# A change to a kernel

A Trainium2 kernel in Tile for eight cores. Each change is traced through the code before it is run; then its result is given, and at the end why.

## The inputs

From the reference program:

~~~python
kernel_name = 'mk_hybrid_d1_jaxref_r8_5093e1'
~~~

The reference program's inputs, by name, type and shape, before any split over the cores:

~~~text
L0_attn_a_x: bfloat16 [8, 256, 128]
L0_attn_a_Win: bfloat16 [128, 512]
L0_attn_a_bin: bfloat16 [512]
L0_attn_a_Wx: bfloat16 [256, 40]
L0_attn_a_bx: bfloat16 [40]
L0_attn_a_Wdt: bfloat16 [8, 256]
L0_attn_a_bdt: bfloat16 [256]
L0_attn_a_A_log: bfloat16 [256, 16]
L0_attn_a_Dp: bfloat16 [256]
L0_attn_a_Wout: bfloat16 [256, 128]
L0_attn_a_bout: bfloat16 [128]
L0_attn_b_ternary_factor_u: bfloat16 [1024, 128]
L0_attn_b_ternary_factor_v: bfloat16 [1024, 128]
L0_ffn_Wp1: bfloat16 [128, 128]
L0_ffn_bp1: bfloat16 [128]
L0_ffn_Wp2: bfloat16 [128, 8]
L0_ffn_bp2: bfloat16 [8]
L0_ffn_W1: bfloat16 [8, 128, 256]
L0_ffn_b1: bfloat16 [8, 256]
L0_ffn_W2: bfloat16 [8, 256, 128]
L0_ffn_b2: bfloat16 [8, 128]
L0_ffn_Wo: bfloat16 [128, 128]
L0_ffn_bo: bfloat16 [128]
~~~

## The kernel

This version passes the check below.

~~~python
import concourse.bass as bass
import concourse.tile as tile
from concourse import mybir
AF = mybir.ActivationFunctionType
ALU = mybir.AluOpType
ET = mybir.EngineType
BF = mybir.dt.bfloat16
HF = mybir.dt.float16
F32 = mybir.dt.float32
U32 = mybir.dt.uint32
FL = "p a b -> p (a b)"
def input_shard_spec():
    return {"L0_attn_a_x": (("core_a", "core_b", "hbm"), None, None)}
def kernel(tc, ins, outs):
    nc = tc.nc
    W = {k.replace("L0_attn_a_", "a_").replace("L0_attn_b_", "b_").replace("L0_ffn_", "f_"): v for k, v in ins.items()}
    with (
        tc.sbuf_pool(name="const", bufs=1) as cp,
        tc.sbuf_pool(name="work", bufs=1) as wp,
        tc.psum_pool(name="psum", bufs=1) as pp,
        tc.tile_pool(name="dram", bufs=1, space=bass.MemoryType.DRAM) as dp,
    ):
        with tc.manual_schedule(engines={ET.PE, ET.Activation, ET.DVE, ET.Pool, ET.SP}):
            _body(tc, nc, W, outs[0], cp, wp, pp, dp)
def _body(tc, nc, W, out, cp, wp, pp, dp):
    V, S, G, T = nc.vector, nc.scalar, nc.gpsimd, nc.tensor
    def ct(shape, dt, name):
        return cp.tile(shape, dt, name=name)
    def wt(shape, dt, name, bufs=1):
        return wp.tile(shape, dt, name=name, tag=name, bufs=bufs)
    def bank(name, dt=F32, n=512):
        return pp.tile([128, n], dt, name=name, tag="w", bufs=3)
    def acc(name):
        return pp.tile([128, 512], F32, name=name, tag="acc", bufs=1)
    def big(name, dt=F32, n=1024):
        return pp.tile([128, n], dt, name=name, tag="F", bufs=2)
    def load(name, shape, src, eng=nc.sync):
        t = ct(shape, BF, name)
        eng.dma_start(out=t[:], in_=src)
        return t
    x0 = load("x0", [128, 2, 128], W["a_x"][0].rearrange("(p b) d -> p b d", b=2))
    win = load("win", [128, 512], W["a_Win"][:, :])
    binr = load("binr", [1, 512], W["a_bin"][None, :], S)
    wx = load("wx", [128, 2, 40], W["a_Wx"].rearrange("(k p) n -> p k n", p=128), S)
    bxr = load("bxr", [1, 40], W["a_bx"][None, :], S)
    wds = ct([65, 256], BF, "wds")
    G.memset(wds[:], 0.0)
    nc.sync.dma_start(out=wds[0:8, :], in_=W["a_Wdt"][:, :])
    nc.sync.dma_start(out=wds[32:40, :], in_=W["a_Wdt"][:, :])
    nc.sync.dma_start(out=wds[64:65, :], in_=W["a_bdt"][None, :])
    alog = load("alog", [128, 2, 16], W["a_A_log"].rearrange("(k p) n -> p k n", p=128))
    with nc.allow_non_contiguous_dma(reason="small column load"):
        dpar = load("dpar", [128, 2], W["a_Dp"].rearrange("(k p) -> p k", p=128))
    un = load("un", [128, 8, 128], W["b_ternary_factor_u"].rearrange("(k p) d -> p k d", p=128))
    vn = load("vn", [128, 8, 128], W["b_ternary_factor_v"].rearrange("(k p) d -> p k d", p=128))
    wout = load("wout", [128, 2, 128], W["a_Wout"].rearrange("(k p) n -> p k n", p=128))
    boutr = load("boutr", [1, 2, 128], W["a_bout"][None, None, :].broadcast_to([1, 2, 128]))
    idf = ct([128, 128], F32, "idf")
    G.memset(idf[:], 0.0)
    G.affine_select(out=idf[:], in_=idf[:], compare_op=ALU.not_equal, fill=1.0, base=0, pattern=[[-1, 128]], channel_multiplier=1)
    S.preload_act_table_set("exp_and_others")
    ones = ct([1, 256], BF, "ones")
    V.memset(ones[:], 1.0)
    idb = ct([128, 128], BF, "idb")
    V.tensor_copy(out=idb[:], in_=idf[:])
    mhalf = ct([128, 3], F32, "mhalf")
    V.memset(mhalf[:], -0.5)
    ones32 = ct([1, 256], F32, "ones32")
    V.memset(ones32[:], 1.0)
    onec = ct([128, 1], HF, "onec")
    V.memset(onec[:], 1.0)
    idh = ct([128, 128], HF, "idh")
    V.tensor_copy(out=idh[:], in_=idf[:])
    dps = wt([65, 256], HF, "dps")
    V.memset(dps[:], 0.0)
    V.memset(dps[64:65, :], 1.0)
    zrow = ct([1, 257], BF, "zrow")
    G.memset(zrow[:], 0.0)
    lomat = ct([128, 2, 128], BF, "lomat")
    G.memset(lomat[:], 0.0)
    avg = ct([128, 128], F32, "avg")
    G.memset(avg[:], 1.0 / 128)
    da = wt([128, 2, 16, 256], F32, "da")
    def warm(n):
        ps = bank("warm")
        for _ in range(n):
            T.matmul(ps[:, :256], lhsT=idb[:], rhs=idb[:, None, :].broadcast_to([128, 2, 128]), start=True, stop=True)
    warm(12)
    G.memset(da[:, :, :, 0:1], 0.0)
    def rstd(rs, n):
        G.tensor_tensor(out=rs[:, :n], in0=rs[:, :n], in1=mhalf[:, :n], op=ALU.pow)
    def eps(out, var):
        V.tensor_scalar(out=out, in0=var, scalar1=1e-5, scalar2=None, op0=ALU.add)
    def ln_stats(xt, more=None, mid=None):
        st = wt([128, 2, 6], F32, "st")
        mv = wt([128, 2, 2], F32, "mv")
        rs = wt([128, 3], F32, "rs")
        V.bn_stats(out=st[:, 1, :], in_=xt[:, 1, :])
        if mid is not None:
            more = mid()
        V.bn_stats(out=st[:, 0, :], in_=xt[:, 0, :])
        for b in (1, 0):
            V.bn_aggr(out=mv[:, b, :], in_=st[:, b, :])
        if more is not None:
            eps(rs[:, 2:3], more)
        eps(rs[:, :2], mv[:, :, 1])
        rstd(rs, 2 if more is None else 3)
        return mv, rs
    def ln_apply(xt, xn, mv, rs):
        for b in (1, 0):
            V.tensor_scalar(out=xn[:, b, :], in0=xt[:, b, :], scalar1=mv[:, b, 0:1], scalar2=rs[:, b : b + 1], op0=ALU.subtract, op1=ALU.mult)
    xn = wt([128, 2, 128], F32, "xn1")
    ln_apply(x0, xn, *ln_stats(x0))
    wxh = ct([128, 2, 40], BF, "wxh")
    G.tensor_scalar(out=wxh[:], in0=wx[:], scalar1=0.5, scalar2=1.0, op0=ALU.mult, op1=ALU.mult)
    wxf = ct([128, 2, 16], F32, "wxf")
    G.tensor_scalar(out=wxf[:], in0=wx[:, :, 24:40], scalar1=0.5, scalar2=1.0, op0=ALU.mult, op1=ALU.mult)
    bxf = ct([1, 16], F32, "bxf")
    G.tensor_copy(out=bxf[:], in_=bxr[:, 24:40])
    dph = ct([128, 2], F32, "dph")
    G.tensor_scalar(out=dph[:], in0=dpar[:], scalar1=0.5, scalar2=1.0, op0=ALU.mult, op1=ALU.mult)
    xnT = wt([128, 256], HF, "xn1T")
    xnTv = xnT[:].rearrange("d (p b) -> d b p", b=2)
    xnlo = wt([128, 1], HF, "xn1lo")
    pt = big("pt")
    for b in (1, 0):
        T.transpose(out=pt[:, (1 - b) * 512 : (1 - b) * 512 + 128], in_=xn[:, b, :], identity=idf[:])
    V.tensor_copy(out=xnTv[:, 1, :], in_=pt[:, :128])
    S.copy(out=xnTv[:, 0, :], in_=pt[:, 512:640])
    xs_ps = [bank("xs_ps"), bank("xs_ps")]
    for k in range(2):
        T.matmul(xs_ps[k][:, :256], lhsT=binr[:, k * 128 : k * 128 + 128], rhs=ones[:], start=True, stop=False)
    xp_ps = bank("xp_ps")
    T.matmul(xp_ps[:40, :256], lhsT=bxr[:], rhs=ones[:], start=True, stop=False)
    z_ps = big("z_ps")
    V.tensor_tensor(out=xnlo[:], in0=pt[:, 127:128], in1=xnT[:, 255:256], op=ALU.subtract)
    th = wt([128, 2, 256], F32, "th")
    xs2 = wt([128, 2, 256], HF, "xs2")
    xsl = wt([128, 2], F32, "xsl")
    xslo = wt([128, 2], HF, "xslo")
    for k in range(2):
        T.matmul(xs_ps[k][:, :256], lhsT=win[:, k * 128 : k * 128 + 128], rhs=xnT[:], start=False, stop=False)
        T.matmul(xs_ps[k][:, 255:256], lhsT=win[:, k * 128 : k * 128 + 128], rhs=xnlo[:], start=False, stop=True)
    for k in range(2):
        c = 256 + k * 128
        T.matmul(z_ps[:, k * 512 : k * 512 + 256], lhsT=binr[:, c : c + 128], rhs=ones[:], start=True, stop=False)
        T.matmul(z_ps[:, k * 512 : k * 512 + 256], lhsT=win[:, c : c + 128], rhs=xnT[:], start=False, stop=False)
        T.matmul(z_ps[:, k * 512 + 255 : k * 512 + 256], lhsT=win[:, c : c + 128], rhs=xnlo[:], start=False, stop=True)
    zv = z_ps[:].rearrange("p (k c) -> p k c", k=2)[:, :, :256]
    z2 = wt([128, 2, 256], F32, "z2")
    zt = wt([128, 2, 256], F32, "zt")
    for k in range(2):
        S.activation(out=th[:, k, :], in_=xs_ps[k][:, :256], func=AF.Tanh, scale=0.5)
    aexp = ct([128, 2, 16], F32, "aexp")
    S.activation(out=aexp[:], in_=alog[:], func=AF.Exp)
    S.activation(out=zt[:], in_=zv, func=AF.Tanh, scale=0.5)
    S.preload_act_table_set("natural_log_exp_and_others")
    for k in range(2):
        V.scalar_tensor_tensor(out=xs2[:, k, :], in0=th[:, k, :], scalar=1.0, in1=xs_ps[k][:, :256], op0=ALU.add, op1=ALU.mult)
        V.scalar_tensor_tensor(out=xsl[:, k : k + 1], in0=th[:, k, 255:256], scalar=1.0, in1=xs_ps[k][:, 255:256], op0=ALU.add, op1=ALU.mult)
    V.tensor_tensor(out=xslo[:], in0=xsl[:], in1=xs2[:, :, 255], op=ALU.subtract)
    for k in range(2):
        T.matmul(xp_ps[:40, :256], lhsT=wxh[:, k, :], rhs=xs2[:, k, :], start=False, stop=False)
    for k in range(2):
        T.matmul(xp_ps[:40, 255:256], lhsT=wxh[:, k, :], rhs=xslo[:, k : k + 1], start=False, stop=(k == 1))
    bp = big("bp")
    T.matmul(bp[:, 0:32], lhsT=ones[:, :128], rhs=bxr[:, None, 8:24].broadcast_to([1, 2, 16]), start=True, stop=False)
    for b in range(2):
        for k in range(2):
            T.matmul(bp[:, b * 16 : b * 16 + 16], lhsT=xs2[:, k, b * 128 : (b + 1) * 128], rhs=wxh[:, k, 8:24], start=False, stop=(b == 1 and k == 1))
    V.tensor_copy(out=dps[0:8, :], in_=xp_ps[:8, :256])
    V.tensor_tensor(out=dps[32:40, :], in0=xp_ps[:8, :256], in1=dps[0:8, :], op=ALU.subtract)
    bt = wt([128, 32], F32, "bt")
    V.tensor_copy(out=bt[:], in_=bp[:, 0:32])
    xpT = wt([40, 256], HF, "xpT")
    S.copy(out=xpT[:], in_=xp_ps[:40, :256])
    cdr = dp.tile([16, 256], HF, name="cdr")
    nc.sync.dma_start(out=cdr[:], in_=xpT[24:40, :])
    cbc = wt([128, 16, 256], HF, "cbc")
    nc.sync.dma_start(out=cbc[:], in_=cdr[:][None, :, :].broadcast_to([128, 16, 256]))
    wp1 = load("wp1", [128, 128], W["f_Wp1"][:, :])
    wp2 = load("wp2", [128, 8], W["f_Wp2"][:, :])
    bp2r = load("bp2r", [1, 8], W["f_bp2"][None, :])
    w1 = load("w1", [128, 8, 256], W["f_W1"].rearrange("e h f -> h e f"))
    b1r = load("b1r", [1, 8, 256], W["f_b1"][None, :, :])
    w2 = load("w2", [128, 8, 2, 128], W["f_W2"].rearrange("e (k p) h -> p e k h", p=128))
    b2r = load("b2r", [1, 8, 128], W["f_b2"][None, :, :])
    wo = load("wo", [128, 128], W["f_Wo"][:, :])
    bor = load("bor", [1, 2, 128], W["f_bo"][None, None, :].broadcast_to([1, 2, 128]))
    cols = ct([128, 4], BF, "cols")
    with nc.allow_non_contiguous_dma(reason="small column load"):
        nc.sync.dma_start(out=cols[:, 0:1], in_=W["a_x"][0, 255, :][:, None])
        nc.sync.dma_start(out=cols[:, 1:2], in_=W["a_bout"][:, None])
        nc.sync.dma_start(out=cols[:, 2:3], in_=W["f_bo"][:, None])
        nc.sync.dma_start(out=cols[:, 3:4], in_=W["f_bp1"][:, None])
    delta = wt([128, 2, 256], F32, "delta")
    dx = wt([128, 2, 256], HF, "dx")
    dta = wt([128, 2, 256], F32, "dta")
    dxT = wt([128, 2, 256], HF, "dxT")
    warm(3)
    dt_ps = [bank("dt_ps"), bank("dt_ps")]
    for k in range(2):
        T.matmul(dt_ps[k][:, :256], lhsT=wds[:, k * 128 : (k + 1) * 128], rhs=dps[:], start=True, stop=True)
    T.matmul(bp[:, 512:528], lhsT=ones32[:, :128], rhs=bxf[:], start=True, stop=False)
    for k in range(2):
        T.matmul(bp[:, 512:528], lhsT=xsl[:, k : k + 1].broadcast_to([128, 128]), rhs=wxf[:, k, :], start=False, stop=(k == 1))
    clast = wt([128, 16], F32, "clast")
    aneg = ct([128, 2, 16], F32, "aneg")
    V.tensor_scalar(out=aneg[:], in0=aexp[:], scalar1=-1.0, scalar2=None, op0=ALU.mult)
    V.scalar_tensor_tensor(out=z2[:], in0=zt[:], scalar=1.0, in1=zv, op0=ALU.add, op1=ALU.mult)
    V.tensor_copy(out=clast[:], in_=bp[:, 512:528])
    dg = wt([128, 2, 16, 128], HF, "dg")
    def diag(n0, nn):
        for b in range(2):
            G.affine_select(
                out=dg[:, b, n0 : n0 + nn, :],
                in_=bt[:, b * 16 + n0 : b * 16 + n0 + nn, None].broadcast_to([128, nn, 128]),
                compare_op=ALU.is_equal, fill=0.0, base=0, pattern=[[0, nn], [-1, 128]], channel_multiplier=1,
            )
    diag(0, 2)
    diag(2, 2)
    dpd = ct([128, 2, 128], BF, "dpd")
    for k in range(2):
        G.affine_select(out=dpd[:, k, :], in_=dph[:, k : k + 1].broadcast_to([128, 128]), compare_op=ALU.is_equal, fill=0.0, base=0, pattern=[[-1, 128]], channel_multiplier=1)
    for g in range(1, 4):
        diag(g * 4, 4)
    def sp_act(k):
        S.activation(out=dta[:, k, :], in_=dt_ps[k][:, :256], func=AF.Abs)
        S.activation(out=dta[:, k, :], in_=dta[:, k, :], func=AF.Exp, scale=-1.0)
        S.activation(out=dta[:, k, :], in_=dta[:, k, :], func=AF.Ln, bias=1.0)
    def sp_dx(k):
        V.scalar_tensor_tensor(out=delta[:, k, :], in0=dt_ps[k][:, :256], scalar=0.0, in1=dta[:, k, :], op0=ALU.max, op1=ALU.add)
        V.tensor_tensor(out=dx[:, k, :], in0=xs2[:, k, :], in1=delta[:, k, :], op=ALU.mult)
    def sp_pool(k):
        rl = wt([128, 256], F32, "rl")
        S.activation(out=rl[:], in_=dt_ps[k][:, :256], func=AF.Relu)
        G.tensor_tensor(out=delta[:, k, :], in0=rl[:], in1=dta[:, k, :], op=ALU.add)
        G.tensor_tensor(out=dx[:, k, :], in0=xs2[:, k, :], in1=delta[:, k, :], op=ALU.mult)
    def sp_dxT(k):
        pt = bank("ptx", HF, 1024)
        for b in range(2):
            T.transpose(out=pt[:, b * 128 : (b + 1) * 128], in_=dx[:, k, b * 128 : (b + 1) * 128], identity=idh[:])
        V.tensor_scalar(out=dxT[:, :, k * 128 : (k + 1) * 128], in0=pt[:, 0:256].rearrange("p (a b) -> p a b", a=2), scalar1=0.5, scalar2=None, op0=ALU.mult)
    hs = wt([128, 2, 16, 256], F32, "hs")
    hc = wt([128, 2, 16, 256], BF, "hc")
    ysum = wt([128, 2], F32, "ysum")
    ysc = wt([128, 16], F32, "ysc")
    groups = [(0, 0, 2, 2), (0, 2, 2, 2), (0, 4, 4, 4), (0, 8, 4, 4), (0, 12, 4, 4), (1, 0, 4, 4), (1, 4, 4, 4), (1, 8, 4, 4), (1, 12, 3, 1), (1, 15, 1, 0)]
    Fs = {}
    def g_exp(i):
        k, g0, gn, _ = groups[i]
        for n in range(g0, g0 + gn):
            S.activation(out=da[:, k, n, 1:], in_=delta[:, k, 1:], func=AF.Exp, scale=aneg[:, k, n : n + 1])
    def g_dbx(i):
        k, g0, gn, _ = groups[i]
        Fs[i] = big("dbx")
        for j in range(gn):
            for b in range(2):
                T.matmul(Fs[i][:, j * 256 + b * 128 : j * 256 + b * 128 + 128], lhsT=dxT[:, b, k * 128 : (k + 1) * 128], rhs=dg[:, b, g0 + j, :], start=True, stop=True)
    def g_scan(i):
        k, g0, gn, _ = groups[i]
        gs = slice(g0, g0 + gn)
        V.tensor_tensor_scan(out=hs[:, k, gs, :].rearrange(FL), data0=da[:, k, gs, :].rearrange(FL), data1=Fs[i][:, : gn * 256], initial=0.0, op0=ALU.mult, op1=ALU.add)
    def g_hc(i):
        k, g0, gn, pn = groups[i]
        step = 2 if i == 7 else 4
        for a in range(g0, g0 + pn, step):
            e = min(a + step, g0 + pn)
            G.tensor_tensor(out=hc[:, k, a:e, :], in0=hs[:, k, a:e, :], in1=cbc[:, a:e, :], op=ALU.mult)
        if pn < gn:
            V.tensor_tensor(out=hc[:, k, g0 + pn : g0 + gn, :], in0=hs[:, k, g0 + pn : g0 + gn, :], in1=cbc[:, g0 + pn : g0 + gn, :], op=ALU.mult)
    def g_sum(i):
        k, g0, gn, pn = groups[i]
        ns = list(range(g0 + pn, g0 + gn)) + list(range(g0, g0 + pn))
        for n in ns:
            T.matmul(y_ps[k][:, :256], lhsT=idb[:], rhs=hc[:, k, n, :], start=False, stop=(i == 4 and n == ns[-1]))
    sp_act(0)
    sp_dx(0)
    g_exp(0)
    warm(6)
    sp_dxT(0)
    g_dbx(0)
    g_exp(1)
    g_dbx(1)
    y_ps = [acc("y_ps"), None]
    def y_init(k):
        if y_ps[k] is None:
            y_ps[k] = bank("y_ps")
        T.matmul(y_ps[k][:, :256], lhsT=dpd[:, k, :], rhs=xs2[:, k, :], start=True, stop=False)
    y_init(0)
    g_scan(0)
    g_exp(2)
    uT = ct([128, 1024], BF, "uT")
    vT = ct([128, 1024], BF, "vT")
    def uvt(src, dst):
        ps = bank("uvt", BF, 1024)
        for k in range(8):
            T.transpose(out=ps[:, k * 128 : (k + 1) * 128], in_=src[:, k, :], identity=idb[:])
        S.mul(out=dst[:], in_=ps[:], mul=1.0 / 32)
    wouth = ct([128, 2, 128], BF, "wouth")
    yz = wt([128, 2, 2, 128], BF, "yz")
    yl = wt([128, 2], F32, "yl")
    bout32 = ct([128, 1], F32, "bout32")
    jm = ct([128, 128], F32, "jm")
    G.tensor_scalar(out=jm[:], in0=idf[:], scalar1=1.0, scalar2=-1.0 / 128, op0=ALU.mult, op1=ALU.add)
    wp1f = ct([128, 128], F32, "wp1f")
    wp2f = ct([128, 8], F32, "wp2f")
    bp2f = ct([1, 8], F32, "bp2f")
    bos = ct([1, 2, 128], BF, "bos")
    pb = "d (p b) -> d b p"
    def last_sum(k):
        V.tensor_tensor_reduce(out=ysc[:], in0=hs[:, k, :, 255], in1=clast[:], scale=1.0, scalar=0.0, op0=ALU.mult, op1=ALU.add, accum_out=ysum[:, k : k + 1])
        V.scalar_tensor_tensor(out=yl[:, k : k + 1], in0=xsl[:, k : k + 1], scalar=dph[:, k : k + 1], in1=ysum[:, k : k + 1], op0=ALU.mult, op1=ALU.add)
    o_ps = None
    woutj = ct([128, 2, 128], F32, "woutj")
    woj = ct([128, 128], F32, "woj")
    cb = ct([128, 2], F32, "cb")
    cj = ct([128, 2], F32, "cj")
    bp1c = ct([128, 1], F32, "bp1c")
    rsum = wt([128, 3], F32, "rsum")
    def centre():
        S.copy(out=bout32[:], in_=cols[:, 1:2])
        for k in range(2):
            S.activation(out=woutj[:, k, :], in_=wout[:, k, :], func=AF.Identity, scale=0.5, accum_out=rsum[:, k : k + 1])
        S.activation(out=woj[:], in_=wo[:], func=AF.Identity, accum_out=rsum[:, 2:3])
        S.mul(out=rsum[:], in_=rsum[:], mul=-1.0 / 128)
        S.copy(out=bp1c[:], in_=cols[:, 3:4])
        S.mul(out=cb[:, 1:2], in_=cols[:, 2:3], mul=0.3)
        S.activation(out=cb[:, 0:1], in_=cols[:, 0:1], func=AF.Identity, bias=bout32[:])
        for k in range(2):
            S.activation(out=woutj[:, k, :], in_=woutj[:, k, :], func=AF.Identity, bias=rsum[:, k : k + 1])
        S.activation(out=woj[:], in_=woj[:], func=AF.Identity, bias=rsum[:, 2:3])
    ysb = wt([128, 256], F32, "ysb")
    n = len(groups)
    for i in range(1, n):
        if i + 1 < n:
            g_dbx(i + 1)
        if i == 1:
            sp_act(1)
            sp_pool(1)
        if i + 2 < n:
            g_exp(i + 2)
        g_scan(i)
        if i == 3:
            sp_dxT(1)
            y_init(1)
        g_hc(i - 1)
        if i >= 3:
            g_sum(i - 3)
        if i == 4:
            uvt(un, uT)
            G.tensor_scalar(out=wouth[:], in0=wout[:], scalar1=0.5, scalar2=1.0, op0=ALU.mult, op1=ALU.mult)
        if i == 5:
            uvt(vn, vT)
        if i == 6:
            centre()
        if i == 7:
            cps = bank("cj")
            T.matmul(cps[:, 0:2], lhsT=jm[:], rhs=cb[:], start=True, stop=True)
            S.copy(out=cj[:], in_=cps[:, 0:2])
            S.preload_act_table_set("gelu_and_others")
            S.copy(out=wp1f[:], in_=wp1[:])
            S.copy(out=wp2f[:], in_=wp2[:])
            S.copy(out=bp2f[:], in_=bp2r[:])
            S.mul(out=bos[:], in_=bor[:], mul=1.0 / 64)
        if i >= 6:
            warm(2)
        if i == 8:
            S.copy(out=ysb[:], in_=y_ps[0][:, :256])
            o_ps = bank("o_ps")
            T.matmul(o_ps[:, :256], lhsT=ones[:, :128], rhs=boutr[:].rearrange(FL), start=True, stop=False)
    g_hc(n - 1)
    for nn in (8, 9, 13, 14, 15, 10, 11, 12):
        T.matmul(y_ps[1][:, :256], lhsT=idb[:], rhs=hc[:, 1, nn, :], start=False, stop=(nn == 12))
    G.tensor_tensor(out=yz[:, 0, :, :], in0=z2[:, 0, :].rearrange(pb, b=2), in1=ysb[:].rearrange(pb, b=2), op=ALU.mult)
    ylz = wt([128, 2], F32, "ylz")
    last_sum(1)
    last_sum(0)
    V.tensor_tensor(out=ylz[:], in0=yl[:], in1=z2[:, :, 255], op=ALU.mult)
    def router_in(xc, sq):
        rt = big("rt")
        T.matmul(rt[:, 0:1], lhsT=avg[:], rhs=sq[:], start=True, stop=True)
        T.matmul(rt[:, 512:513], lhsT=wp1f[:], rhs=xc, start=True, stop=True)
        return rt
    oc = big("oc")
    for k in range(2):
        T.matmul(oc[:, 0:1], lhsT=woutj[:, k, :], rhs=ylz[:, k : k + 1], start=(k == 0), stop=(k == 1))
    xc1 = wt([128, 1], F32, "xc1")
    V.tensor_tensor(out=yz[:, 1, :, :], in0=z2[:, 1, :].rearrange(pb, b=2), in1=y_ps[1][:, :256].rearrange(pb, b=2), op=ALU.mult)
    V.tensor_tensor(out=xc1[:], in0=oc[:, 0:1], in1=cj[:, 0:1], op=ALU.add)
    sq1 = wt([128, 1], F32, "sq1")
    V.tensor_tensor(out=sq1[:], in0=xc1[:], in1=xc1[:], op=ALU.mult)
    V.tensor_tensor(out=lomat[:, :, 127], in0=ylz[:], in1=yz[:, :, 1, 127], op=ALU.subtract)
    for k in (1, 0):
        for b in range(2):
            T.matmul(o_ps[:, b * 128 : (b + 1) * 128], lhsT=yz[:, k, b, :], rhs=wouth[:, k, :], start=False, stop=False)
    for k in range(2):
        T.matmul(o_ps[:, 128:256], lhsT=lomat[:, k, :], rhs=wouth[:, k, :], start=False, stop=(k == 1))
    rt1 = router_in(xc1[:], sq1)
    x1 = wt([128, 2, 128], F32, "x1")
    V.tensor_tensor(out=x1[:].rearrange(FL), in0=x0[:].rearrange(FL), in1=o_ps[:, :256], op=ALU.add)
    rsr1 = wt([128, 1], F32, "rsr1")
    eps(rsr1[:], rt1[:, 0:1])
    rstd(rsr1, 1)
    def ffn(xt, xo, router=None, rt=None, rsr=None):
        rts = [rt]
        def mid():
            rts[0] = router()
            return rts[0][:, 0:1]
        mv, rs = ln_stats(xt, mid=None if router is None else mid)
        rt = rts[0]
        h1 = wt([128, 1], F32, "h1")
        S.activation(out=h1[:], in_=rt[:, 512:513], func=AF.Gelu, scale=rs[:, 2:3] if rsr is None else rsr[:], bias=bp1c[:])
        op = acc("op")
        T.matmul(op[:, :256], lhsT=ones[:, :128], rhs=bos[:].rearrange(FL), start=True, stop=False)
        lp = bank("lp")
        T.matmul(lp[:1, 0:8], lhsT=ones32[:, 0:1], rhs=bp2f[:], start=True, stop=False)
        T.matmul(lp[:1, 0:8], lhsT=h1[:], rhs=wp2f[:], start=False, stop=True)
        def choose():
            mx = wt([1, 8], F32, "mx")
            ix = wt([1, 8], U32, "ix")
            V.max(out=mx[:], in_=lp[:1, 0:8])
            V.max_index(out=ix[:], in_max=mx[:], in_values=lp[:1, 0:8])
            return ix
        if rsr is not None:
            ix = choose()
        xn = wt([128, 2, 128], HF, "xnf")
        ln_apply(xt, xn, mv, rs)
        base = wt([128, 2, 128], F32, "base")
        G.tensor_tensor(out=base[:], in0=xt[:], in1=xn[:], op=ALU.add)
        xnT = wt([128, 256], HF, "xnfT")
        pt = big("ptf", HF, 2048)
        for b in (1, 0):
            T.transpose(out=pt[:, (1 - b) * 1024 : (1 - b) * 1024 + 128], in_=xn[:, b, :], identity=idh[:])
        if rsr is None:
            ix = choose()
        V.tensor_copy(out=xnT[:, 128:256], in_=pt[:, :128])
        S.copy(out=xnT[:, 0:128], in_=pt[:, 1024:1152])
        e = T.value_load(ix[0:1, 0:1], min_val=0, max_val=7)
        w1v = w1[:].rearrange("p e f -> p (e f)")
        b1v = b1r[:].rearrange("p e f -> p (e f)")
        w2v = w2[:].rearrange("p e k h -> p (e k h)")
        b2v = b2r[:].rearrange("p e f -> p (e f)")
        hps = [bank("hp"), bank("hp")]
        hT = wt([128, 2, 256], HF, "hT")
        bb = big("bb")
        for k in range(2):
            T.matmul(bb[:, k : k + 1], lhsT=b1v[:, bass.ds(e * 256 + k * 128, 128)], rhs=ones[:, 0:1], start=True, stop=True)
        b1c = wt([128, 2], F32, "b1c")
        V.tensor_copy(out=b1c[:], in_=bb[:, 0:2])
        for k in range(2):
            T.matmul(hps[k][:, :256], lhsT=w1v[:, bass.ds(e * 256 + k * 128, 128)], rhs=xnT[:], start=True, stop=True)
            S.activation(out=hT[:, k, :], in_=hps[k][:, :256], func=AF.Gelu, bias=b1c[:, k : k + 1])
        rr = [big("rr"), big("rr")]
        for b in range(2):
            T.matmul(rr[b][:, 0:128], lhsT=b2v[:, bass.ds(e * 128, 128)], rhs=ones[:, :128], start=True, stop=False)
        warm(1)
        for k in range(2):
            for b in range(2):
                T.matmul(rr[b][:, 0:128], lhsT=w2v[:, bass.ds(e * 256 + k * 128, 128)], rhs=hT[:, k, b * 128 : b * 128 + 128], start=False, stop=(k == 1))
        rT = [wt([128, 128], HF, "rT0"), wt([128, 128], HF, "rT1")]
        S.mul(out=rT[0][:], in_=rr[0][:, 0:128], mul=1.0 / 64)
        V.tensor_scalar(out=rT[1][:], in0=rr[1][:, 0:128], scalar1=1.0 / 64, scalar2=None, op0=ALU.mult)
        warm(2)
        for b in (1, 0):
            T.matmul(op[:, b * 128 : (b + 1) * 128], lhsT=rT[b][:], rhs=wo[:], start=False, stop=(b == 0))
        V.scalar_tensor_tensor(out=xo[:].rearrange(FL), in0=op[:, :256], scalar=0.3 * 64, in1=base[:].rearrange(FL), op0=ALU.mult, op1=ALU.add)
        return rr, rs
    x2 = wt([128, 2, 128], F32, "x2")
    rr2, rs1 = ffn(x1, x2, rt=rt1, rsr=rsr1)
    rl2 = wt([128, 1], F32, "rl2")
    xc2 = wt([128, 1], F32, "xc2")
    xn = wt([128, 2, 128], HF, "xn3")
    V.scalar_tensor_tensor(out=xc2[:], in0=xc1[:], scalar=rsr1[:, 0:1], in1=xc1[:], op0=ALU.mult, op1=ALU.add)
    mv, rs = ln_stats(x2)
    V.tensor_copy(out=rl2[:], in_=rr2[1][:, 127:128])
    V.tensor_tensor(out=xc2[:], in0=xc2[:], in1=cj[:, 1:2], op=ALU.add)
    warm(16)
    ln_apply(x2, xn, mv, rs)
    qT = wt([128, 256], HF, "qT")
    pts = {}
    for b in (1, 0):
        pts[b] = big("pt3", HF, 2048)
        T.transpose(out=pts[b][:, :128], in_=xn[:, b, :], identity=idh[:])
    V.tensor_copy(out=qT[:, 128:256], in_=pts[1][:, :128])
    S.copy(out=qT[:, 0:128], in_=pts[0][:, :128])
    quv = wt([128, 8, 2, 256], HF, "quv")
    uvn = wt([128, 8, 2, 2, 128], HF, "uvn")
    q1 = wt([128, 8, 2, 256], HF, "q1")
    sums = wt([128, 2, 8], F32, "sums")
    gp = acc("gp")
    tqs = {}
    def p_quv(k):
        ks = slice(k * 128, (k + 1) * 128)
        ps = bank("quv_ps")
        T.matmul(ps[:, 0:256], lhsT=uT[:, ks], rhs=qT[:], start=True, stop=True)
        T.matmul(ps[:, 256:512], lhsT=vT[:, ks], rhs=qT[:], start=True, stop=True)
        V.tensor_copy(out=quv[:, k, :, :].rearrange(FL), in_=ps[:])
    def p_F(k, j):
        Fp = big("Fp")
        for b in range(2):
            for hh in range(2):
                pr = slice(hh * 64, hh * 64 + 64)
                c = hh * 512 + b * 256
                T.matmul(Fp[:, c : c + 256], lhsT=quv[pr, k, j, b * 128 : b * 128 + 128], rhs=quv[pr, k, 1 - j, :], start=True, stop=True)
        tq = wt([128, 2, 2, 256], HF, f"tq{j}", bufs=4 - 2 * j)
        S.activation(out=tq[:].rearrange("p a b c -> p (a b c)"), in_=Fp[:], func=AF.Tanh, scale=0.5)
        tqs[k, j] = tq
    tqT = {}
    def p_T(k):
        tqT[k] = wt([128, 2, 2, 2, 128], HF, "tqT", bufs=3)
        nc.sync.dma_start_transpose(out=tqT[k][:].rearrange("p a b c d -> p (a b c) d"), in_=tqs[k, 0][:].rearrange("p a b c -> p (a b c)"))
    def p_uvT(k):
        nc.sync.dma_start_transpose(out=uvn[:, k : k + 2, :, :, :].rearrange("p k a b c -> p (k a b) c"), in_=quv[:, k : k + 2, :, :].rearrange("p k a b -> p (k a b)"))
    def p_qp(k, j):
        ps = bank("qp")
        for b in range(2):
            for hh in range(2):
                rhs = tqT[k][:, hh, :, b, :] if (j == 1 and k in tqT) else tqs[k, j][:, hh, b, :]
                T.matmul(ps[hh * 64 : hh * 64 + 64, 0:256], lhsT=uvn[:, k, j, b, hh * 64 : hh * 64 + 64], rhs=rhs, start=(b == 0), stop=(b == 1))
        V.tensor_scalar(out=q1[:, k, j, :], in0=ps[:, :256], scalar1=sums[:, j, k : k + 1], scalar2=None, op0=ALU.add)
    def p_gp(k, j, last=False):
        w = (vn, un)[j]
        for b in range(2):
            bs = slice(b * 128, b * 128 + 128)
            T.matmul(gp[:, bs], lhsT=q1[:, k, j, bs], rhs=w[:, k, :], start=False, stop=False)
        T.matmul(gp[:, 256:257], lhsT=w[:, k, :], rhs=q1[:, k, j, 255:256], start=False, stop=last)
    for b in range(2):
        T.matmul(gp[:, 300:301], lhsT=xn[:, b, :], rhs=onec[:], start=(b == 0), stop=(b == 1))
    qsb = wt([128, 1], HF, "qsb")
    V.tensor_copy(out=qsb[:], in_=gp[:, 300:301])
    warm(2)
    ps_u, ps_v = bank("quv_u"), bank("quv_v")
    T.matmul(ps_u[:, 0:256], lhsT=uT[:, 0:128], rhs=qT[:], start=True, stop=True)
    T.matmul(ps_v[:, 0:256], lhsT=vT[:, 0:128], rhs=qT[:], start=True, stop=True)
    V.tensor_copy(out=quv[:, 0, 0, :], in_=ps_u[:, 0:256])
    S.copy(out=quv[:, 0, 1, :], in_=ps_v[:, 0:256])
    p_quv(1)
    for k in range(8):
        ks = slice(k * 128, (k + 1) * 128)
        T.matmul(gp[:, 304 + k : 305 + k], lhsT=uT[:, ks], rhs=qsb[:], start=True, stop=True)
        T.matmul(gp[:, 312 + k : 313 + k], lhsT=vT[:, ks], rhs=qsb[:], start=True, stop=True)
    V.tensor_copy(out=sums[:].rearrange(FL), in_=gp[:, 304:320])
    p_uvT(0)
    p_F(0, 0)
    p_T(0)
    p_quv(2)
    warm(2)
    p_F(1, 0)
    p_quv(3)
    p_uvT(2)
    p_T(1)
    T.matmul(gp[:, :257], lhsT=ones[:, :128], rhs=zrow[:], start=True, stop=False)
    def p_xc2():
        rc = bank("rc")
        T.matmul(rc[:, 0:1], lhsT=woj[:], rhs=rl2[:], start=True, stop=True)
        V.scalar_tensor_tensor(out=xc2[:], in0=rc[:, 0:1], scalar=0.3, in1=xc2[:], op0=ALU.mult, op1=ALU.add)
    for k in range(8):
        if k + 2 < 8:
            p_F(k + 2, 0)
            if k + 2 >= 5:
                p_F(k + 2, 1)
        if k < 4:
            p_quv(k + 4)
        if k in (1, 3):
            p_uvT(k + 3)
        if k + 2 < 5:
            p_T(k + 2)
        p_qp(k, 0)
        if k >= 2:
            p_qp(k - 2, 1)
        if k >= 1:
            p_gp(k - 1, 0)
        if k >= 3:
            p_gp(k - 3, 1)
        if k == 6:
            p_xc2()
    p_qp(6, 1)
    p_qp(7, 1)
    p_gp(7, 0)
    p_gp(5, 1)
    p_gp(6, 1)
    p_gp(7, 1, True)
    gc = wt([128, 1], F32, "gc")
    V.tensor_copy(out=gc[:], in_=gp[:, 256:257])
    gj = big("gj")
    T.matmul(gj[:, 0:1], lhsT=jm[:], rhs=gc[:], start=True, stop=True)
    x3 = wt([128, 2, 128], F32, "x3")
    V.scalar_tensor_tensor(out=x3[:].rearrange(FL), in0=gp[:, :256], scalar=1.0 / 64, in1=x2[:].rearrange(FL), op0=ALU.mult, op1=ALU.add)
    xc3 = wt([128, 1], F32, "xc3")
    def router3():
        V.scalar_tensor_tensor(out=xc3[:], in0=gj[:, 0:1], scalar=1.0 / 64, in1=xc2[:], op0=ALU.mult, op1=ALU.add)
        sq = wt([128, 1], F32, "sq")
        V.tensor_tensor(out=sq[:], in0=xc3[:], in1=xc3[:], op=ALU.mult)
        return router_in(xc3[:], sq)
    x4 = wt([128, 2, 128], BF, "x4")
    ffn(x3, x4, router3)
    every = wt([128, 8, 256], BF, "every")
    with tc.collective(replica_groups=[list(range(8))], shared_outs=[every[:]], sems=1) as cc:
        (recv,) = cc.sems
        cc.remote_dma_broadcast_einops(every[:], x4[:].rearrange(FL), remote_sem=recv, repeat="R p f -> S p R f")
        cc.wait_inc(recv, 16, acquire=[every[:]])
    nc.sync.dma_start(out=out[:, :, :].rearrange("r (p b) d -> p r (b d)", b=2), in_=every[:])
~~~

## The check

Each version is built for the chip and then run in the instruction-level simulator with its race detector on. The run must end, and the outputs must be finite and agree with the reference within bounds. A version can fail by a data race, a semaphore race, a deadlock, NaN or inf, wrong values, a read of memory that it has not written, or a refusal by the build. The simulator fills memory that was never written with NaN and refuses most reads of bytes that still belong to an earlier tile. Tile gives a tile its slot at its first write; tiles of one tag take their slots in the order in which the code first writes them, while other ready work may be reordered; a deadlock over slots is found when the kernel is built.

## Change 1, to the kernel above

~~~diff
--- before.py
+++ after.py
@@ -91,21 +91,22 @@
         G.tensor_tensor(out=rs[:, :n], in0=rs[:, :n], in1=mhalf[:, :n], op=ALU.pow)
     def eps(out, var):
         V.tensor_scalar(out=out, in0=var, scalar1=1e-5, scalar2=None, op0=ALU.add)
-    def ln_stats(xt, more=None, mid=None):
+    def ln_stats(xt, router=None):
         st = wt([128, 2, 6], F32, "st")
         mv = wt([128, 2, 2], F32, "mv")
         rs = wt([128, 3], F32, "rs")
-        V.bn_stats(out=st[:, 1, :], in_=xt[:, 1, :])
-        if mid is not None:
-            more = mid()
-        V.bn_stats(out=st[:, 0, :], in_=xt[:, 0, :])
+        for b in (1, 0):
+            V.bn_stats(out=st[:, b, :], in_=xt[:, b, :])
         for b in (1, 0):
             V.bn_aggr(out=mv[:, b, :], in_=st[:, b, :])
-        if more is not None:
-            eps(rs[:, 2:3], more)
         eps(rs[:, :2], mv[:, :, 1])
-        rstd(rs, 2 if more is None else 3)
-        return mv, rs
+        if router is None:
+            rstd(rs, 2)
+            return mv, rs
+        rt, var = router()
+        eps(rs[:, 2:3], var)
+        rstd(rs, 3)
+        return mv, rs, rt
     def ln_apply(xt, xn, mv, rs):
         for b in (1, 0):
             V.tensor_scalar(out=xn[:, b, :], in0=xt[:, b, :], scalar1=mv[:, b, 0:1], scalar2=rs[:, b : b + 1], op0=ALU.subtract, op1=ALU.mult)
@@ -304,6 +305,7 @@
     jm = ct([128, 128], F32, "jm")
     G.tensor_scalar(out=jm[:], in0=idf[:], scalar1=1.0, scalar2=-1.0 / 128, op0=ALU.mult, op1=ALU.add)
     wp1f = ct([128, 128], F32, "wp1f")
+    wp1r = ct([128, 128], F32, "wp1r")
     wp2f = ct([128, 8], F32, "wp2f")
     bp2f = ct([1, 8], F32, "bp2f")
     bos = ct([1, 2, 128], BF, "bos")
@@ -353,13 +355,16 @@
         if i == 5:
             uvt(vn, vT)
         if i == 6:
+            S.copy(out=wp1r[:], in_=wp1[:])
             centre()
         if i == 7:
+            wps = bank("wps")
+            T.matmul(wps[:, :128], lhsT=jm[:], rhs=wp1r[:], start=True, stop=True)
+            S.copy(out=wp1f[:], in_=wps[:, :128])
             cps = bank("cj")
             T.matmul(cps[:, 0:2], lhsT=jm[:], rhs=cb[:], start=True, stop=True)
             S.copy(out=cj[:], in_=cps[:, 0:2])
             S.preload_act_table_set("gelu_and_others")
-            S.copy(out=wp1f[:], in_=wp1[:])
             S.copy(out=wp2f[:], in_=wp2[:])
             S.copy(out=bp2f[:], in_=bp2r[:])
             S.mul(out=bos[:], in_=bor[:], mul=1.0 / 64)
@@ -379,7 +384,8 @@
     V.tensor_tensor(out=ylz[:], in0=yl[:], in1=z2[:, :, 255], op=ALU.mult)
     def router_in(xc, sq):
         rt = big("rt")
-        T.matmul(rt[:, 0:1], lhsT=avg[:], rhs=sq[:], start=True, stop=True)
+        n = sq.shape[1]
+        T.matmul(rt[:, 0:n], lhsT=avg[:], rhs=sq[:], start=True, stop=True)
         T.matmul(rt[:, 512:513], lhsT=wp1f[:], rhs=xc, start=True, stop=True)
         return rt
     oc = big("oc")
@@ -403,12 +409,10 @@
     eps(rsr1[:], rt1[:, 0:1])
     rstd(rsr1, 1)
     def ffn(xt, xo, router=None, rt=None, rsr=None):
-        rts = [rt]
-        def mid():
-            rts[0] = router()
-            return rts[0][:, 0:1]
-        mv, rs = ln_stats(xt, mid=None if router is None else mid)
-        rt = rts[0]
+        if router is None:
+            mv, rs = ln_stats(xt)
+        else:
+            mv, rs, rt = ln_stats(xt, router)
         h1 = wt([128, 1], F32, "h1")
         S.activation(out=h1[:], in_=rt[:, 512:513], func=AF.Gelu, scale=rs[:, 2:3] if rsr is None else rsr[:], bias=bp1c[:])
         op = acc("op")
@@ -503,7 +507,7 @@
                 pr = slice(hh * 64, hh * 64 + 64)
                 c = hh * 512 + b * 256
                 T.matmul(Fp[:, c : c + 256], lhsT=quv[pr, k, j, b * 128 : b * 128 + 128], rhs=quv[pr, k, 1 - j, :], start=True, stop=True)
-        tq = wt([128, 2, 2, 256], HF, f"tq{j}", bufs=4 - 2 * j)
+        tq = wt([128, 2, 2, 256], HF, f"tq{j}", bufs=5 - 2 * j)
         S.activation(out=tq[:].rearrange("p a b c -> p (a b c)"), in_=Fp[:], func=AF.Tanh, scale=0.5)
         tqs[k, j] = tq
     tqT = {}
@@ -518,7 +522,10 @@
             for hh in range(2):
                 rhs = tqT[k][:, hh, :, b, :] if (j == 1 and k in tqT) else tqs[k, j][:, hh, b, :]
                 T.matmul(ps[hh * 64 : hh * 64 + 64, 0:256], lhsT=uvn[:, k, j, b, hh * 64 : hh * 64 + 64], rhs=rhs, start=(b == 0), stop=(b == 1))
-        V.tensor_scalar(out=q1[:, k, j, :], in0=ps[:, :256], scalar1=sums[:, j, k : k + 1], scalar2=None, op0=ALU.add)
+        if (k, j) in ((5, 1), (7, 0), (6, 1)):
+            S.activation(out=q1[:, k, j, :], in_=ps[:, :256], func=AF.Identity, bias=sums[:, j, k : k + 1])
+        else:
+            V.tensor_scalar(out=q1[:, k, j, :], in0=ps[:, :256], scalar1=sums[:, j, k : k + 1], scalar2=None, op0=ALU.add)
     def p_gp(k, j, last=False):
         w = (vn, un)[j]
         for b in range(2):
@@ -542,57 +549,61 @@
         T.matmul(gp[:, 312 + k : 313 + k], lhsT=vT[:, ks], rhs=qsb[:], start=True, stop=True)
     V.tensor_copy(out=sums[:].rearrange(FL), in_=gp[:, 304:320])
     p_uvT(0)
+    p_quv(2)
     p_F(0, 0)
-    p_T(0)
-    p_quv(2)
-    warm(2)
-    p_F(1, 0)
     p_quv(3)
     p_uvT(2)
+    p_F(1, 0)
+    p_T(0)
     p_T(1)
     T.matmul(gp[:, :257], lhsT=ones[:, :128], rhs=zrow[:], start=True, stop=False)
+    p_quv(4)
+    p_F(2, 0)
+    p_quv(5)
+    p_uvT(4)
+    p_F(3, 0)
+    p_T(2)
     def p_xc2():
         rc = bank("rc")
         T.matmul(rc[:, 0:1], lhsT=woj[:], rhs=rl2[:], start=True, stop=True)
         V.scalar_tensor_tensor(out=xc2[:], in0=rc[:, 0:1], scalar=0.3, in1=xc2[:], op0=ALU.mult, op1=ALU.add)
+    Fs_at = {1: ((4, 0),), 2: ((5, 0),), 3: ((5, 1), (6, 0)), 4: ((6, 1), (7, 0)), 5: ((7, 1),)}
     for k in range(8):
-        if k + 2 < 8:
-            p_F(k + 2, 0)
-            if k + 2 >= 5:
-                p_F(k + 2, 1)
-        if k < 4:
-            p_quv(k + 4)
-        if k in (1, 3):
-            p_uvT(k + 3)
-        if k + 2 < 5:
-            p_T(k + 2)
+        for f in Fs_at.get(k, ()):
+            p_F(*f)
         p_qp(k, 0)
         if k >= 2:
             p_qp(k - 2, 1)
+        if k < 2:
+            p_quv(k + 6)
+        if k == 1:
+            p_uvT(6)
+            p_T(3)
+            p_T(4)
         if k >= 1:
             p_gp(k - 1, 0)
         if k >= 3:
             p_gp(k - 3, 1)
-        if k == 6:
+        if k == 5:
             p_xc2()
     p_qp(6, 1)
     p_qp(7, 1)
+    p_gp(5, 1)
     p_gp(7, 0)
-    p_gp(5, 1)
     p_gp(6, 1)
     p_gp(7, 1, True)
-    gc = wt([128, 1], F32, "gc")
-    V.tensor_copy(out=gc[:], in_=gp[:, 256:257])
-    gj = big("gj")
-    T.matmul(gj[:, 0:1], lhsT=jm[:], rhs=gc[:], start=True, stop=True)
+    xr3 = wt([128, 2], F32, "xr3")
+    V.scalar_tensor_tensor(out=xr3[:, 0:1], in0=gp[:, 256:257], scalar=1.0 / 64, in1=xc2[:], op0=ALU.mult, op1=ALU.add)
     x3 = wt([128, 2, 128], F32, "x3")
     V.scalar_tensor_tensor(out=x3[:].rearrange(FL), in0=gp[:, :256], scalar=1.0 / 64, in1=x2[:].rearrange(FL), op0=ALU.mult, op1=ALU.add)
-    xc3 = wt([128, 1], F32, "xc3")
+    V.tensor_tensor(out=xr3[:, 1:2], in0=xr3[:, 0:1], in1=xr3[:, 0:1], op=ALU.mult)
     def router3():
-        V.scalar_tensor_tensor(out=xc3[:], in0=gj[:, 0:1], scalar=1.0 / 64, in1=xc2[:], op0=ALU.mult, op1=ALU.add)
-        sq = wt([128, 1], F32, "sq")
-        V.tensor_tensor(out=sq[:], in0=xc3[:], in1=xc3[:], op=ALU.mult)
-        return router_in(xc3[:], sq)
+        rt = router_in(xr3[:, 0:1], xr3)
+        m2 = wt([128, 2], F32, "m2")
+        V.tensor_copy(out=m2[:], in_=rt[:, 0:2])
+        V.scalar_tensor_tensor(out=m2[:, 0:1], in0=m2[:, 0:1], scalar=m2[:, 0:1], in1=m2[:, 1:2], op0=ALU.mult, op1=ALU.subtract)
+        V.tensor_scalar(out=m2[:, 1:2], in0=m2[:, 0:1], scalar1=-1.0, scalar2=0.0, op0=ALU.mult, op1=ALU.max)
+        return rt, m2[:, 1:2]
     x4 = wt([128, 2, 128], BF, "x4")
     ffn(x3, x4, router3)
     every = wt([128, 8, 256], BF, "every")
~~~

### Trace

**1. The hunks, in order.**
- `ln_stats`: takes `router` and returns a third value when one is given. `rs[:, 2:3]` is filled after the router runs.
- `wp1r`: new const tile, [128,128] F32.
- i==6 and i==7: `wp1r` copy, a new `wps` bank (tag `w`), and `wp1f` now read from PSUM.
- `router_in`: the statistics matmul has width `n = sq.shape[1]`.
- `ffn`: takes `rt` from `ln_stats`.
- `tq`: bufs 4/2 become 5/3.
- `p_qp`: three of the adds move to ACT.
- Pair loop: new order of `p_quv`, `p_F`, `p_T`, `p_uvT`. `warm(2)` is dropped and `p_xc2` moves to k=5.
- Tail: `gc`, `gj` and `xc3` are replaced by `xr3` and `m2`. `gp[:, 256:257]` is read directly.

**2. `ln_stats` callers.** `ln_apply(x0, xn, *ln_stats(x0))` and `mv, rs = ln_stats(x2)` pass no router and get two values. `mv, rs, rt = ln_stats(xt, router)` gets three. `rs[:, 2:3]` is written by `eps(rs[:, 2:3], var)` before `rstd(rs, 3)`, and `h1` reads it afterwards. Closed.

**3. `wp1f`.** Is it still written before `router_in` reads it? `S.copy(out=wp1r[:], in_=wp1[:])` runs at i=6. `T.matmul(wps[:, :128], lhsT=jm[:], rhs=wp1r[:] ...)` runs at i=7, and ACT then copies to `wp1f`. `rt1` comes after the loop. jm = I − 1/128 is symmetric, so the product is the weight with each column's mean over the rows taken out. For `xc1`, already centred through `woutj` and `cj`, the result is unchanged.

**4. Tag `w` at i=7.** `y_ps[1]` holds one of three slots, while `wps` and `cps` take the others. The following `warm(2)` needs one of those back, and ACT's copies to `wp1f` and `cj` release both. PE reaches `wps` after `g_dbx(8)` and `g_sum(4)`. Those wait on `g_scan(6)` and on products issued at i=5, not on the ACT copies of i=7. No cycle.

**5. The new variance.** `rt[:, 0:2]` receives the mean and E[x²] from `xr3`, both columns of which are written beforehand. `m2[:, 0:1]` becomes mean² − E[x²], and `m2[:, 1:2]` becomes max(−that, 0), the variance. `wp1f` centres the other product, so the mean left in `xr3` cancels. The arithmetic is fp32 and `xc2` is centred, so only the small mean of the update enters the subtraction. Columns 0:2 and 512 lie in different banks of `rt`. Values agree.

**6. Pair loop, data.** `p_uvT(2)` follows `p_quv(3)`, `p_uvT(4)` follows `p_quv(5)`, and `p_uvT(6)` at k=1 follows `p_quv(7)`. `p_F(4,0)` at k=1 reads `quv` 4. `p_F(6,0)` at k=3 reads `quv` 6, written at k=0. `p_qp(5,1)` at k=7 uses `tqs[5,1]` from k=3, and `p_qp(3,1)` at k=5 uses `tqT[3]` from k=1. `p_qp(7,1)` after the loop uses `tqs[7,1]` from k=5. Every reader has an earlier writer.

**7. Slots of `tq`, `tqT` and `F`.** `tq0` holds 0–4. Tile 5 (k=2) needs tile 0 released by `p_qp(0,0)` (k=0) and `p_T(0)`. Tile 6 (k=3) needs tile 1, and tile 7 (k=4) needs tile 2, all with earlier readers. `tq1` holds 5, 6 and 7 with no reuse.

`tqT` has three slots. `p_T(3)` at k=1 waits on SP for `p_qp(0,1)` at k=2, and `p_T(4)` waits for `p_qp(1,1)` at k=3. Could PE be blocked by that? `p_uvT(6)` precedes both on SP. Up to k=4 PE needs only `tqT[0..2]`, already issued, and no later `tq0` tile reuses slots 3 or 4. No cycle. The `F` slots are freed by tanh in order.

**8. ACT adds.** `S.activation(... AF.Identity, bias=sums[:, j, k : k + 1])` reads PSUM, takes a [128,1] F32 SBUF bias and writes fp16 SBUF, all legal for ScalarE. The Trainium skill's ScalarE page lists identity-like functions as filler in every table set. The last tanh, (7,1), is issued at k=5 and precedes these three adds, so none waits behind it in a cycle.

**9. `gp`.** `xr3` and `x3` read it after `p_gp(7, 1, True)`. Moving `p_gp(5,1)` ahead of `p_gp(7,0)` only reorders additions. The zero-row start matmul still precedes all of them.

**10. SBUF space.** A `tq` tile is 2·2·256·2 = 2048 bytes per partition. One more slot on each of two tags adds 4096, `wp1r` adds 512, and `gc`/`xc3`/`sq` against `xr3`/`m2` saves 32. Does it still fit? The full sum, each tile rounded up to 32 bytes:
- Const pool, first part (`x0` to `avg`): 12736.
- `wxh`, `wxf`, `bxf`, `dph`, `aexp`: 512.
- FFN weights `w1`, `b1r`, `w2`, `b2r`: 14336. `wp1`, `wp2`, `bp2r`, `wo`, `bor`, `cols`: 1120.
- `aneg`, `dpd`, `uT`, `vT`: 4736.
- `wouth`, `bout32`, `jm`, `wp1f`, `wp1r`, `wp2f`, `bp2f`, `bos`, `woutj`, `woj`, `cb`, `cj`, `bp1c`: 4288.
- Const total: 37728.

Work pool:
- `da` and `hs` 65536, `hc` 16384, `cbc` and `dg` 16384: 98304.
- `quv`, `uvn`, `q1`: 24576.
- `tq0` 10240, `tq1` 6144, `tqT` 6144: 22528.
- `th`, `z2`, `zt`, `delta`, `dta`: 10240. `xs2`, `dx`, `dxT`, `rl`, `xn1`, `yz`, `ysb`, `x1`, `base`, `hT`, `x2`, `x3`: 12288. `every`: 4096.
- 512-byte tiles `dps`, `xn1T`, `xpT`, `xnf`, `xnfT`, `xn3`, `qT`, `x4`: 4096. `rT0`, `rT1`: 512.
- Small tiles: 1056.
- Work total: 177696.

Together 215424 bytes. The Trainium skill's SBUF page gives 224 KiB active less 16 KiB of descriptor scratch, about 208 KiB. The old version comes to 215424 − 4576 = 210848, which fits by about 2,000 bytes. The new one is over by about 2,600. Rounding accounts for only about 1 KiB, so dropping it does not bring the total under the limit.

**11. Can tiles share space?** Each `wt` name is its own tag and each `ct` its own name. Both pools stay open for the whole body, so lifetimes do not fold these sums. Names used more than once (`xnf`, `base`, `hT`, `st` among them) were counted once.

**12. Weighing.** Order, slots, values and operands all close. The only fault found is capacity: two extra `tq` slots and `wp1r` take the SBUF total past the usable 208 KiB. The skill page writes that limit as approximate, which leaves some doubt. The forecast is that the build refuses the kernel for lack of SBUF space.

Verdict before the run: the build refuses it (chance of passing: 30 in 100).

### Result

The version was refused by the build.

~~~text
ValueError: Not enough space for pool "work" with 173.53125 kb per partition, max_allocated=0 in MemoryType.SB. There was 171 kb per partition left
Pool allocated at kernel.py:24
~~~

## Trying a fix

Step 10 found this fault: its work total of 177696 bytes is the message's 173.53125 kb, against 171 kb left, an excess of 2592 bytes. A repair must free that much; `quv` can inherit the slot of `cbc`, dead by then, so the added tiles stay.

~~~diff
--- before.py
+++ after.py
@@ -489,5 +489,5 @@
     V.tensor_copy(out=qT[:, 128:256], in_=pts[1][:, :128])
     S.copy(out=qT[:, 0:128], in_=pts[0][:, :128])
-    quv = wt([128, 8, 2, 256], HF, "quv")
+    quv = wt([128, 8, 2, 256], HF, "cbc")
     uvn = wt([128, 8, 2, 2, 128], HF, "uvn")
     q1 = wt([128, 8, 2, 256], HF, "q1")
~~~

Both tiles take 8192 bytes per partition, so the work pool falls to 169504 bytes, 165.53125 kb, below 171 kb. The last reads of `cbc` are in `g_hc(n - 1)` and earlier; `quv` is first written after the first feed-forward block, so its slot wait closes no cycle. Each part of `quv` is written before it is read. What remains is a fault hidden by the refusal, in the pair loop or the new router variance, whose traced order and values hold. Chance of passing: 88 in 100.

The patched version passed the check.

The pass confirms that sharing the slot of `cbc` cures the shortage with all of change 1 kept; the patched version was not run on a chip. The first write of `quv` already follows those reads through the data, so no overlap is given up. The 2592 bytes take "171 kb" as exact; step 10 counts about 2,600. The run does not test the pair-loop order or the router variance separately. `uvn` and `q1` could share the slots of `dg` and `hc` likewise.

## Why change 1 failed

A pool's size is the sum over its tags of `bufs` times the largest tile, and both pools stay open for the whole body. Without `offset=`, tiles share a slot only by tag, so a dead tile under its own tag still costs its bytes. The usable size rests on the Trainium skill's SBUF page, as step 10 uses it. Before the change, `bufs=4 - 2 * j` and the absence of `wp1r` kept the sum about 2 KiB below it.

On a chip. The build refuses this version, so no program exists and nothing reaches a chip.

The trace in hindsight. Step 10 decided it, and step 11 supplied the condition: each `wt` name is its own tag. The result removes the doubt of step 12 about the approximate limit, since about 208 KiB less 37728 bytes gives about 171 KiB, close to the message's figure. The refusal tests none of steps 4 and 7 on slots, 5 on the variance and 8 on the ACT adds; the patched version leaves those lines as they were, and its pass bears them out together under the check.

To carry over. When a change raises `bufs`, adds a tag or enlarges the largest tile of a tag, add up all the SBUF pools that are open together, in padded bytes, against the usable SBUF. Big tiles whose uses do not overlap can share a tag.
